# A change to a kernel

A Trainium2 kernel in raw Bass for eight cores. Each change is traced through the code before it is run; then its result is given, and at the end why.

## The inputs

From the reference program:

~~~python
kernel_name = 'mk_conv_preact_d2_conv_nhwc192_r2_f5de6b'
~~~

The reference program's inputs, by name, type and shape, before any split over the cores:

~~~text
x: float32 [16, 32, 32, 96]
L0_conv_Wq: float32 [96, 8, 32]
L0_conv_bq: float32 [8, 32]
L0_conv_Wk: float32 [98, 8, 32]
L0_conv_bk: float32 [8, 32]
L0_conv_Wv: float32 [98, 8, 32]
L0_conv_bv: float32 [8, 32]
L0_conv_Wo: float32 [8, 32, 96]
L0_conv_bo: float32 [96]
L1_conv_A: float32 [96, 96]
L1_conv_Bv: float32 [96]
L1_conv_Cv: float32 [96]
L1_conv_Dv: float32 [96]
L1_conv_res_scale: float32 [1]
~~~

## The kernel

This version passes the check below. Parts that the changes do not touch are left out, as marked.

~~~python
import concourse.bass as bass
from concourse import mybir
from contextlib import ExitStack
def after(eng, semaphore, count):
    if count > 0:
        eng.wait_ge(semaphore, count)
def scan_pieces(chunks, length, groups, ends_first):
    pieces, place, last = [], {}, length - 1
    def piece(name, powers, c0, c1, j, shift, src_j, *needs):
        place[name] = len(pieces)
        pieces.append((powers, c0, c1, j, shift, src_j, max([place[n] + 1 for n in needs], default=0)))
    def inside(c):
        return f"inside{next(n for n, (c0, c1) in enumerate(groups) if c0 <= c < c1)}.{last}"
    def end(c, powers):
        before = inside(0) if c == 1 else f"end{c - 1}"
# ... lines 16 to 33 left out
def conv_attention_scan(nc, ins, out, shape, heads, depth, groups):
    B, H, W, C = shape
    f32 = mybir.dt.float32
    ALU, ACT, AX = mybir.AluOpType, mybir.ActivationFunctionType, mybir.AxisListType
    P = 128
    N_TOK = H * W
    HP, WP = H + 2, W + 2
    BR, BC = 4, 8
    KR, KC = BR + 2, BC + 2
    NB, NQ, NK, KPAD = W // BC, BR * BC, KR * KC, 64
    STRIPS = H // BR
    SLOTS = B * STRIPS
    HG = heads // 2
    QC = NB * NQ
    CA = C + 3
    NSEQ = H + W + 2
    CHUNK = 4
# ... lines 51 to 53 left out
    NJ = N_TOK // P
    K_ROWS = [[(0, 6), (6, 8), (14, 10), (24, 10)], [(0, 10), (10, 12), (22, 12)]]
    VALUE_BUFS = 3
    V_ROWS, V_PAIRS = [(0, 12), (12, 24), (24, HP)], NB // 2
    V_KEYS = KC * max(r1 - r0 for r0, r1 in V_ROWS)
    WIN_SLOTS = [-1, 0, 3, 7, 8, 10]
    V_SLOTS = [0, 1, 1, 2, 4, 5, 7, 8, 9, 10, 11, 12]
# ... lines 61 to 64 left out
    y_v = out.rearrange("b h w c -> b (h w c)").rearrange("b (p n) -> b p n", p=P)
    PLACES = ("early", "mid", "late", "end")
    JOBS = {(-1, n): job for n, job in enumerate([("XT", 0, 0), ("XT", 0, 1), ("G1", 0), ("K", 0, 0, 0), ("K", 0, 0, 1)])}
    JOBS |= {(0, "early"): ("K", 0, 1, 0), (0, "mid"): ("K", 0, 1, 1), (1, "mid"): ("K", 0, 2, 0), (2, "early"): ("K", 0, 2, 1),
             (2, "end"): ("XT", 1, 0), (3, "early"): ("XT", 1, 1), (3, "late"): ("K", 0, 3, 0), (4, "early"): ("K", 0, 3, 1),
             (5, "mid"): ("G1", 1), (7, "early"): ("K", 1, 0, 0), (7, "mid"): ("K", 1, 0, 1),
# ... lines 71 to 95 stand in the diff
        wo = sb("wo", [P, 2, C])
        rows_in = sb("rows_in", [2, heads * depth + W + H])
        wv_rows, pos = rows_in[:, 0:heads * depth], rows_in[:, heads * depth:]
        wv_pos = sb("wv_pos", [P, 2, 2])
        drift = sb("drift", [2, C])
        lines = sb("lines", [C, W + H])
# ... lines 102 to 105 left out
        POWER = {1: A1, 2: A2, 3: A3, 4: A4}
        vecs = sb("vecs", [C, 5])
        bvec, cvec, dvec, res_vec, bovec = (vecs[:, n:n + 1] for n in range(5))
        drvec, minus_b = made_vecs[:, 0:1], made_vecs[:, 1:2]
        by_token = sb("by_token", [P, 2, NJ * C])
# ... lines 111 to 117 stand in the diff
        q_sb = sb("q_sb", [P, 2, 2, QC])
        DS = depth + 1
        v_tok = sb("v_tok", [P, 2, NB, 2, HG, DS])
        v_sb = sb("v_sb", [P, VALUE_BUFS, NB, 2, HG, DS])
        mx = sb("mx", [P, 2, heads])
        rsum = sb("rsum", [P, 2, heads])
        probs = sb("probs", [P, 2, heads, KPAD])
        pt_sb = sb("pt_sb", [P, 2, HG, NB, NQ])
# ... lines 126 to 128 left out
        STATS2 = 4
        stats2 = sb("stats2", [C, 2, STATS2, 6])
        gn2 = sb("gn2", [C, 2, 4])
# ... lines 132 to 138 left out
        gain = sb("gain", [C, 2, 2])
        direct = sb("direct", [C, 2, 2, H])
        weighed_lines = sb("weighed_lines", [C, 2, H])
# ... lines 142 to 151 stand in the diff
        def count(s, g):
            return s + 1 + (g or 0)
        def heads_of(g):
# ... lines 155 to 172 stand in the diff
        turned, ot_ready = sem("turned"), sem("ot_ready")
        projected, x1_ready, q_done, q_ready = (sem(n) for n in ("projected", "x1_ready", "q_done", "q_ready"))
        v_done, v_ready = sem("v_done"), sem("v_ready")
        win_ready = sem("win_ready")
        v_loaded = [sem(f"v_loaded{n}") for n in range(VALUE_BUFS)]
        xp_ready, res_ready, scale2 = (sem(n) for n in ("xp_ready", "res_ready", "scale2"))
        stats1_done, guarded1, rstd1 = (sem(n) for n in ("stats1_done", "guarded1", "rstd1"))
        stats2_done, averaged2, guarded2, rstd2 = (sem(n) for n in ("stats2_done", "averaged2", "guarded2", "rstd2"))
        members_made = sem("members_made")
        g2_done = sem("g2_done")
# ... lines 183 to 195 left out
        y_ready = [sem("y_ready0"), sem("y_ready1")]
        y_pool = sem("y_pool")
        out_done = [sem("out_done0"), sem("out_done1")]
# ... lines 199 to 213 stand in the diff
        def key_part(i, part, keys):
            r0, n = K_ROWS[i][part]
            return keys.rearrange("p (r w) -> p r w", w=WP)[:, r0:r0 + n, :]
        def key_bank(i, part, bank):
            n = K_ROWS[i][part][1]
            return bank[:, 0:n * WP].rearrange("p (r w) -> p r w", w=WP)
        def value_parts(s):
            i, n = divmod(s, STRIPS)
            parts = [(len(V_ROWS) * i + g, max(r0, BR * n), min(r1, BR * n + KR)) for g, (r0, r1) in enumerate(V_ROWS)]
            return [p for p in parts if p[1] < p[2]]
        def loads_of(s):
            return 16 * sum(2 * len(value_parts(n)) for n in range(s % VALUE_BUFS, s + 1, VALUE_BUFS))
        def groups_at(slot):
# ... lines 227 to 238 stand in the diff
            return state[:, i].rearrange("c a j n -> c (a j) n")[:, t0:t1, W:W + H]
        def diagonal(i, k):
            return state[:, i].rearrange("c a j n -> c (a j) n")[:, :, W + H + k]
        POOL_CHUNKS = [[(0, 4), (4, 8)], [(0, 2), (2, 4), (4, 6)]]
        DVE_CHUNKS = (6, 8)
        POOL_ROWS = H // 2
# ... lines 245 to 278 left out
        def _(sp):
            sp.dma_start(ident, ins["constants"][:, 0:P]).then_inc(norm_in, 16)
            half = slice(NJ // 2 * C, NJ * C)
# ... lines 282 to 289 stand in the diff
            sp.dma_start(by_token[:, 1, :], x_v[1]).then_inc(x_loaded, 16)
            sp.dma_start(xp[C:CA, 1, :], ins["pos_k"]).then_inc(pos_in[1], 16)
            def load_values(s):
                after(sp, pv_done, s - VALUE_BUFS + 1)
                for g, r0, r1 in value_parts(s):
                    sp.wait_ge(v_ready, V_PAIRS * (g + 1))
                    n, first = divmod(s, STRIPS)[1], V_ROWS[g % len(V_ROWS)][0]
                    dst, src = KC * (r0 - BR * n), KC * (r0 - first)
                    for e in range(2):
                        sp.dma_start(v_sb[KPAD * e + dst:KPAD * e + dst + KC * (r1 - r0), s % VALUE_BUFS, :, e].rearrange("k b j d -> k b (j d)"),
                                     v_tok[src:src + KC * (r1 - r0), g % 2, :, e].rearrange("k b j d -> k b (j d)")).then_inc(v_loaded[s % VALUE_BUFS], 16)
            sp.wait_ge(values_zeroed, 1)
            sp.wait_ge(ones_made, 1)
            for s in range(SLOTS):
                load_values(s)
            for i in range(2):
                for u in range(2):
                    sp.wait_ge(out_copied[i], u + 1)
                    half = slice(NJ // 2 * C * u, NJ // 2 * C * (u + 1))
                    sp.dma_start(y_v[i][:, half], by_token[:, i, half]).then_inc(stored, 16)
            sp.wait_ge(stored, 16 * 4)
        @block.tensor
        def _(pe):
            def scores(s):
# ... lines 314 to 344 stand in the diff
                g, pair = divmod(m, V_PAIRS)
                i, part = divmod(g, len(V_ROWS))
                r0, r1 = V_ROWS[part]
                after(pe, v_ready, m)
                pe.wait_ge(win_ready, g + 1)
                for t in range(2):
                    dst = v_ps[0:KC * (r1 - r0), heads * depth * t:heads * depth * (t + 1)].rearrange("k (e j d) -> k e j d", e=2, d=depth)
                    done = nc.tensor.matmul(dst, xw[:, g % 2, 2 * pair + t, 0:KC * (r1 - r0)], wv.rearrange("c (j e d) -> c e j d", e=2, d=depth),
                                            start=True, stop=True)
                done.then_inc(v_done, 1)
            def transposes(s, g=None):
# ... lines 356 to 362 stand in the diff
                done.then_inc(transposed, 1)
            def weighted(s, g=None):
                pe.wait_ge(v_loaded[s % VALUE_BUFS], loads_of(s))
# ... lines 366 to 389 stand in the diff
                        pe.wait_ge(ot_ready, s + 1 + half)
                    done = nc.tensor.matmul(proj_bank(s), wo[:, half, :], ot_sb[:, s % 2, half, :],
                                            start=(half == 0), stop=(half == 1))
                done.then_inc(projected, 1)
            def group_statistics(bank, stats):
                stats = stats[:, :, :].rearrange("c k n -> c (k n)")
                n = stats.shape[1]
                for m in range(MEMBERS):
                    done = nc.tensor.matmul(bank[0:C, n * m:n * m + n], members[:, m, :], stats, start=True, stop=True)
                return done
            def run_job(job):
                bank = BANK_OF.get(job, job_ps)
                if job[0] == "XT":
                    i, u = job[1:]
                    for j in range(NJ // 2):
                        jj = u * (NJ // 2) + j
                        done = nc.tensor.transpose(bank[0:C, P * j:P * j + P], by_token[:, i, C * jj:C * jj + C], ident)
                elif job[0] == "K":
                    _, i, part, hg = job
                    done = nc.tensor.matmul(key_bank(i, part, bank), wk[:, P * hg:P * hg + P], key_part(i, part, xp[:, i, :]), start=True, stop=True)
                else:
                    done = group_statistics(bank, stats1 if job[0] == "G1" else stats2[:, job[1]])
                done.then_inc(job_done, 1)
            def job_slot(s, where):
                job = JOBS.get((s, where))
# ... lines 415 to 427 stand in the diff
                    pe.wait_ge(stats1_done, 2 * (i + 1))
                elif job[0] == "G2":
                    pe.wait_ge(stats2_done, STATS2 * (i + 1))
                elif job[0] == "K":
                    pe.wait_ge(xp_ready, 2 * i + 2)
                run_job(job)
            def power_round(r):
                if r:
                    pe.wait_ge(power_made, r)
                else:
                    pe.wait_ge(scan_in, SCAN_IN)
                for n, (_, left, right) in enumerate(ROUNDS[r]):
                    dst = scan_ps[0:C, C * n:C * n + C]
                    if left is None:
                        done = nc.tensor.transpose(dst, powers[:, right, :], ident[0:C, 0:C])
# ... lines 443 to 445 left out
            def scan_product(i, p):
# ... lines 447 to 458 left out
                for j, power in enumerate(terms):
                    done = nc.tensor.matmul(scan_bank(i, p)[:, :, j, :], powers[:, POWER[power], :], state[:, i, c0 - shift:c1 - shift, src_j, :],
                                            start=True, stop=True)
                done.then_inc(scan_mm[i], 1)
            def out_transposes(i, u):
                pe.wait_ge(y_ready[i], u + 1)
                after(pe, y_pool, i * u)
                for j in range(NJ // 2):
                    done = nc.tensor.transpose(OUT_BANKS[i][u][:, C * j:C * j + C], y_cm[:, i, u * (NJ // 2) + j, :], ident[0:C, 0:C])
                done.then_inc(out_done[i], 1)
            def keep_busy(n, bank):
                for _ in range(n):
                    nc.tensor.matmul(bank[:, 0:P], blank[:, :], blank[:, :], start=True, stop=True)
            pe.wait_ge(blank_zeroed, 1)
            keep_busy(7, pt_ps)
            pe.wait_ge(norm_in, 16)
            for u in range(2):
# ... lines 476 to 488 stand in the diff
            for g in range(2):
                done = nc.tensor.matmul(scan_ps[0:2, 0:C], wv_pos[:, g, :], wo[:, g, :], start=(g == 0), stop=(g == 1))
            done.then_inc(drift_done, 1)
            keep_busy(1, pt_ps)
            pe.wait_ge(weights_in, 16)
            pe.wait_ge(pos_in[0], 16)
            pe.wait_ge(borders_zeroed, 1)
            pe.wait_ge(xp_ready, 1)
            run_job(("K", 0, 0, 0))
# ... lines 498 to 504 stand in the diff
                scores(s)
                for k in pieces_at(s, 1):
                    scan_product(0, k)
# ... lines 508 to 512 left out
                    weighted(s - 2)
                for k in pieces_at(s, 2):
                    scan_product(0, k)
# ... lines 516 to 521 stand in the diff
                for m in pairs_at(s)[-1:]:
                    values(m)
                if 1 <= s < LAST:
                    transposes(s - 1)
                for k in pieces_at(s, 3):
                    scan_product(0, k)
# ... lines 528 to 535 stand in the diff
                    turn(s - 2)
                job_slot(s, "end")
                if POWER_SLOT <= s < POWER_SLOT + len(ROUNDS):
                    power_round(s - POWER_SLOT)
            weighted(LAST - 1)
# ... lines 541 to 546 left out
            turn(LAST, 0)
            scan_product(0, next(rest))
            turn(LAST, 1)
            project(LAST - 1)
# ... lines 551 to 559 stand in the diff
            for u in range(2):
                out_transposes(0, u)
            keep_busy(6, scan_ps)
# ... lines 563 to 565 left out
        def _(act):
            def windows(g):
                i, part = divmod(g, len(V_ROWS))
                r0, r1 = V_ROWS[part]
# ... lines 570 to 572 left out
                src = bass.AP(tensor=first.tensor, offset=first.offset, ap=[first.ap[0], [BC, NB], [WP, r1 - r0], [1, KC]])
                nc.scalar.activation(xw[:, g % 2, :, 0:KC * (r1 - r0)].rearrange("p b (r w) -> p b r w", w=KC), src, ACT.Copy).then_inc(win_ready, 1)
            def exps(s, g=None):
                act.wait_ge(shifted, count(s, g))
                pr = probs[:, s % 2, heads_of(g), 0:NK]
                nc.scalar.activation(pr, pr, ACT.Exp, scale=SCALE).then_inc(exped, 1)
# ... lines 579 to 585 stand in the diff
                readers = [s for s in range(SLOTS) if g - 2 in [part[0] for part in value_parts(s)]]
                for s in readers[-VALUE_BUFS:]:
                    act.wait_ge(v_loaded[s % VALUE_BUFS], loads_of(s))
                act.wait_ge(v_done, m + 1)
                nc.scalar.activation(v_tok[0:n, g % 2, 2 * pair:2 * pair + 2].rearrange("k b e j d -> k (b e j) d")[:, :, 0:depth],
                                     v_ps[0:n, :].rearrange("k (h d) -> k h d", d=depth), ACT.Copy)\
                    .then_inc(v_ready, 1)
            def pt_copy(s, g=None):
                after(act, pv_done, s - 1)
                act.wait_ge(transposed, count(s, g))
# ... lines 596 to 598 left out
            def ot_copy(s, g=None):
                after(act, projected, s - 1)
                act.wait_ge(turned, count(s, g))
                h0, h1 = (0, 2) if g is None else (g, g + 1)
                nc.scalar.activation(ot_sb[:, s % 2, h0:h1].rearrange("p g q -> p (g q)"), ot_bank(g)[:, QC * h0:QC * h1], ACT.Copy).then_inc(ot_ready, 1)
            def drain_job(job):
                bank = BANK_OF.get(job, job_ps)
                act.wait_ge(job_done, done_at(job))
                if job[0] == "XT":
# ... lines 608 to 630 stand in the diff
                tokens = x1[:, i, :].rearrange("c (h w) -> c w h", w=W)
                nc.scalar.activation(rows(i, t0, t1), tokens[:, t0:t1], ACT.Identity, bias=b_bv[:, i, :], scale=s_bv[:, i, :])\
                    .then_inc(in_act[i], 1)
            def own_part(i):
                act.wait_ge(gain_ready, i + 1)
                nc.scalar.activation(own[:, i, :], x1[:, i, :], ACT.Identity, bias=gain[:, i, 1:2], scale=gain[:, i, 0:1]).then_inc(own_ready[i], 1)
            def weigh_down(i, c0, c1):
                act.wait_ge(scan_add[i], pieces_through(PIECES[i], c1 - 1))
                after(act, down_pool[0], i * len(POOL_CHUNKS[0]))
                dst = weighed[:, 0, chunk_rows(c0, c1)].rearrange("c (h w) -> c h w", w=W)
                nc.scalar.activation(dst, down(i, c0, c1), ACT.Copy, scale=cvec).then_inc(down_weighed[i], 1)
            def weigh_along(i, c0, c1):
                act.wait_ge(scan_add[i], len(PIECES[i]) if c1 == CHUNKS else pieces_through(PIECES[i], c1 - 1))
                after(act, y_ready[0], 2 * i)
                dst = weighed[:, 1, :].rearrange("c (h w) -> c h w", w=W)[:, :, CHUNK * c0:CHUNK * c1]
                nc.scalar.activation(dst, along(i, c0, c1), ACT.Copy, scale=cvec).then_inc(along_weighed[i], 1)
            def out_copy(i, u):
                act.wait_ge(out_done[i], u + 1)
                n = NJ // 2 * C
# ... lines 650 to 682 stand in the diff
                if s >= 3:
                    ot_copy(s - 3)
                if s == SCAN_FROM:
                    scan_inputs(0, 0, HALF)
                    scan_inputs(0, HALF, H)
# ... lines 688 to 727 left out
                    out_copy(i, u)
        @block.vector
# ... lines 730 to 737 stand in the diff
                after(dve, shifted, s - 1)
                nc.vector.tensor_reduce(mx[:, s % 2, heads_of(g)], probs[:, s % 2, heads_of(g), 0:NK], AX.X, ALU.max).then_inc(maxed, 1)
            def normalize_heads(s, g=None):
                order = "p (h d) -> p h d"
                by_heads = o_bank(g)[:, 0:heads * DS].rearrange(order, d=DS)[:, heads_of(g)]
                dve.wait_ge(pv_done, count(s, g))
                nc.vector.reciprocal(rsum[:, s % 2, heads_of(g)].unsqueeze(2), by_heads[:, :, depth:DS]).then_inc(recipd, 1)
                after(dve, turned, s - 1)
                dve.wait_ge(recipd, count(s, g))
                o_heads = by_heads[:, :, 0:depth]
                nc.vector.tensor_tensor(o_sb[:, s % 2, :].rearrange(order, d=depth)[:, heads_of(g)], o_heads,
                                        rsum[:, s % 2, heads_of(g)].unsqueeze(2).broadcast_to(list(o_heads.shape)), ALU.mult).then_inc(o_ready, 1)
# ... lines 750 to 759 left out
            def moments2(i, k):
                n = N_TOK // STATS2
                dve.wait_ge(x1_ready, STRIPS * i + (k + 1) * STRIPS // STATS2)
                nc.vector.bn_stats(stats2[:, i, k, :], x1[:, i, n * k:n * k + n]).then_inc(stats2_done, 1)
            def group_moments(gn, bank, parts, averaged, made):
                nc.vector.bn_aggr(gn[:, 0:2], bank[0:C, 0:MEMBERS * parts * 6]).then_inc(averaged[0], 1)
                dve.wait_ge(*averaged)
                nc.vector.tensor_scalar(gn[:, 2:3], gn[:, 1:2], EPS, None, ALU.add).then_inc(made, 1)
            def normalize(i, part):
                r0, r1 = NORM_ROWS[part]
                dve.wait_ge(rstd1, i + 1)
                nc.vector.tensor_scalar(xp_img[i][0:C, 1 + r0:1 + r1, 1:W + 1], x_cm[:, W * r0:W * r1].rearrange("c (h w) -> c h w", w=W),
                                        gn1[:, 0:1], gn1[:, 3:4], ALU.subtract, ALU.mult).then_inc(xp_ready, 1)
            def drain_keys(job):
# ... lines 774 to 794 stand in the diff
                dve.wait_ge(rstd2, i + 1)
                nc.vector.scalar_tensor_tensor(b_bv[:, i, :], gn[:, 3:4], minus_b, mean2[:, i, :], ALU.mult, ALU.mult)
                nc.vector.tensor_tensor(s_bv[:, i, :], gn[:, 3:4], bvec, ALU.mult)
                nc.vector.tensor_tensor(s_dr[:, i, :], gn[:, 3:4], drvec, ALU.mult).then_inc(scale2, 1)
# ... lines 799 to 803 left out
            def scan_sum(i, p):
                dve.wait_ge(scan_mm[i], p + 1)
                terms, c0, c1, j = PIECES[i][p][:4]
                dst = state[:, i, c0:c1, j:j + len(terms), :]
# ... lines 808 to 822 left out
            def add_down(i, c0, c1):
                dve.wait_ge(scan_add[i], pieces_through(PIECES[i], c1 - 1))
                dve.wait_ge(own_ready[i], 1)
                part = own[:, i, chunk_rows(c0, c1)].rearrange("c (h w) -> c h w", w=W)
                nc.vector.scalar_tensor_tensor(part, down(i, c0, c1), cvec, part, ALU.mult, ALU.add).then_inc(down_dve, 1)
            def finish(u):
                dve.wait_ge(lines_added[1], 2)
                dve.wait_ge(along_weighed[1], len(ALONG_CHUNKS[1]) - 1 + u)
                part = slice(0, H if u == 0 else POOL_ROWS)
                nc.vector.tensor_tensor(y_half(1, u)[:, part], half_of(weighed[:, 1, :], u)[:, part], half_of(own[:, 1, :], u)[:, part], ALU.add)\
                    .then_inc(y_ready[1], 1)
            def power_copy(r):
                dve.wait_ge(power_done, r + 1)
                first, n = ROUNDS[r][0][0], len(ROUNDS[r])
# ... lines 837 to 858 stand in the diff
                for p in pieces_at(s, 0):
# ... lines 860 to 866 stand in the diff
                    dve.wait_ge(borders_zeroed, 2)
                    normalize(1, 0)
# ... lines 869 to 899 left out
                if s == 4:
                    nc.vector.tensor_tensor(drvec, dvec, res_vec, ALU.add)
                    nc.vector.tensor_scalar(minus_b, bvec, -1.0, None, ALU.mult).then_inc(dr_made, 1)
# ... lines 903 to 910 left out
            add_residual(LAST - 1)
            add_residual(LAST)
# ... lines 913 to 919 stand in the diff
                scan_inputs(1, CHUNK * c0, CHUNK * c1)
                if n == 0:
                    nc.vector.tensor_scalar(diagonal(1, 1), x1[:, 1, LINES[1]], mean2[:, 1, :], s_bv[:, 1, :], ALU.subtract, ALU.mult)\
# ... lines 923 to 935 left out
        def _(pool):
# ... lines 937 to 958 left out
            def add_lines(source):
                for k, line in enumerate(LINES):
                    nc.gpsimd.tensor_tensor(own[:, 0, line], own[:, 0, line], source[:, k, :], ALU.add).then_inc(lines_added[0], 1)
            def finish(u):
                pool.wait_ge(along_weighed[0], len(ALONG_CHUNKS[0]))
                pool.wait_ge(lines_added[0], 4)
# ... lines 965 to 978 stand in the diff
            nc.gpsimd.memset(xp[0:C, 1, :], 0.0).then_inc(borders_zeroed, 1)
            nc.gpsimd.memset(v_tok[:, :, :, :, :, depth:DS], 1.0).then_inc(ones_made, 1)
            nc.gpsimd.memset(v_sb[:, :, :, :, :, :], 0.0).then_inc(values_zeroed, 1)
            shift(0)
            pool.wait_ge(lines_made, 1)
            of_columns, of_rows = lines[:, 0:W].unsqueeze(1), lines[:, W:W + H].unsqueeze(2)
            nc.gpsimd.tensor_tensor(fixed[:, :].rearrange("c (h w) -> c h w", w=W), of_columns.broadcast_to([C, H, W]),
                                    of_rows.broadcast_to([C, H, W]), ALU.add).then_inc(fixed_made, 1)
            pool.wait_ge(fixed_made, 1)
            for s in range(1, SLOTS):
                for g in halves(s):
# ... lines 990 to 998 stand in the diff
                if s == 6:
                    residual(1)
                if s == LAST:
# ... lines 1002 to 1004 left out
                if s == NORM2_SLOT + 1:
                    pool.wait_ge(guarded2, 1)
# ... lines 1007 to 1009 left out
            pool.wait_ge(guarded2, 2)
# ... lines 1011 to 1036 left out
    mask = _np.full((br * bc, pad), -1e30)
    mask[:, :kr * kc] = _np.where(near.reshape(br * bc, kr * kc), 0, -1e30)
    rows, cols = _np.meshgrid(_np.arange(-1, h + 1) - (h - 1) / 2, _np.arange(-1, w + 1) - (w - 1) / 2, indexing="ij")
# ... lines 1040 to 1053 left out
    heads, depth = given["L0_conv_bq"].shape
# ... lines 1055 to 1059 left out
    wv, wo = given["L0_conv_Wv"].reshape(-1, hd), given["L0_conv_Wo"].reshape(2, hd // 2, c)
# ... lines 1061 to 1076 left out
~~~

## The check

Each version is built for the chip and then run in the instruction-level simulator with its race detector on. The run must end, and the outputs must be finite and agree with the reference within bounds. A version can fail by a data race, a semaphore race, a deadlock, NaN or inf, wrong values, a read of memory that it has not written, or a refusal by the build. The simulator fills memory that was never written with NaN and refuses most reads of bytes that still belong to an earlier tile.

## Change 1, to the kernel above

~~~diff
--- before.py
+++ after.py
@@ -71,25 +71,24 @@
              (8, "early"): ("K", 1, 1, 0), (8, "mid"): ("K", 1, 1, 1), (10, "early"): ("K", 1, 2, 0), (10, "mid"): ("K", 1, 2, 1),
              (11, "early"): ("G2", 0)}
     ORDER = sorted(JOBS, key=lambda at: (at[0], PLACES.index(at[1]) if at[0] >= 0 else at[1]))
-    def drains(job):
-        if job[:3] == ("K", 0, 0):
-            return 0
-        return 2 if job[0] == "K" else 1
+    def drained_by_act(job):
+        return job[0] == "XT" or (job[0] == "K" and job[3] == 0)
     def done_at(job):
         return [JOBS[at] for at in ORDER].index(job) + 1
-    def drained_at(job, this=1):
-        return sum(drains(JOBS[at]) for at in ORDER[:done_at(job) - 1 + this])
+    def drains_to(job):
+        return sum(drained_by_act(JOBS[at]) == drained_by_act(job) for at in ORDER[:done_at(job)])
     ctx = ExitStack()
     with ctx:
         def sb(name, dims, dt=f32):
             return ctx.enter_context(nc.sbuf_tensor(name, dims, dt))
-        def pb(name):
-            return ctx.enter_context(nc.psum_tensor(name, [P, 512], f32))
+        def pb(name, banks=1):
+            return ctx.enter_context(nc.psum_tensor(name, [P, 512 * banks], f32))
         def sem(name):
             return ctx.enter_context(nc.semaphore(name))
         fixed_in = sb("fixed_in", [P, P + KPAD])
         ident = fixed_in[:, 0:P]
         members = sb("members", [C, MEMBERS, C])
+        parity = sb("parity", [P, 2])
         mask = fixed_in[:, P:P + NK].unsqueeze(1).broadcast_to([P, heads, NK])
         weights = sb("weights", [CA, 3, heads * depth])
         wk, wq, wv = (weights[:, n, :] for n in range(3))
@@ -111,7 +110,7 @@
         x_cm = sb("x_cm", [C, N_TOK])
         xp = sb("xp", [CA, 2, HP * WP])
         x_res = sb("x_res", [C, 2, N_TOK])
-        k_bd = sb("k_bd", [P, 2, 2, HG, HP * WP])
+        k_bd = sb("k_bd", [P, 2, 2, 2, HP * WP])
         stats1 = sb("stats1", [C, 2, 6])
         gn1 = sb("gn1", [C, 4])
         xw = sb("xw", [CA, 2, NB, V_KEYS])
@@ -142,10 +141,11 @@
         own = sb("own", [C, 2, N_TOK])
         weighed = sb("weighed", [C, 2, N_TOK])
         y_cm = sb("y_cm", [C, 2, NJ, P])
-        score_ps, pt_ps, o_ps, ot_ps, scan_ps, qo_ps, v_ps, job_ps = (
-            pb(n) for n in ("score_ps", "pt_ps", "o_ps", "ot_ps", "scan_ps", "qo_ps", "v_ps", "job_ps"))
-        SCAN_BANKS = [[scan_ps], [v_ps, score_ps, ot_ps]]
-        OUT_BANKS = [[job_ps, pt_ps], [qo_ps, o_ps]]
+        score_ps = pb("score_ps", 2)
+        score_banks = [score_ps[:, 0:512], score_ps[:, 512:1024]]
+        pt_ps, op_ps, qt_ps, scan_ps, v_ps, job_ps = (pb(n) for n in ("pt_ps", "op_ps", "qt_ps", "scan_ps", "v_ps", "job_ps"))
+        SCAN_BANKS = [[scan_ps], [v_ps, score_banks[0], qt_ps, score_banks[1]]]
+        OUT_BANKS = [[job_ps, pt_ps], [qt_ps, op_ps]]
         LAST = SLOTS - 1
         def halves(s):
             return (0, 1) if s == LAST else (None,)
@@ -155,18 +155,22 @@
             return slice(0, heads) if g is None else slice(HG * g, HG * g + HG)
         def pairs_of(g):
             return range(HG) if g is None else range(HG // 2 * g, HG // 2 * (g + 1))
-        def score_bank(g):
-            return v_ps if g == 1 else score_ps
+        def scores_of(g):
+            banks = score_ps[:, :].rearrange("p (r h k) -> p r h k", r=2, k=KPAD)[:, :, 0:HG, 0:NK]
+            return banks if g is None else banks[:, g:g + 1]
+        def by_bank(ap, g):
+            n = 2 if g is None else 1
+            return ap.rearrange("p (r h) k -> p r h k", r=n)
         def pt_bank(g):
             return job_ps if g == 1 else pt_ps
         def o_bank(g):
-            return o_ps if g is None else score_bank(g)
+            return op_ps if g is None else score_banks[g]
         def ot_bank(g):
-            return ot_ps if g is None else pt_bank(g)
+            return qt_ps[:, 2 * QC:4 * QC] if g is None else pt_bank(g)
         def proj_bank(s):
-            return o_ps[0:C, 0:QC] if s == LAST else qo_ps[0:C, 2 * QC:3 * QC]
+            return v_ps[0:C, 0:QC] if s in (LAST - 2, LAST) else op_ps[0:C, 3 * QC:4 * QC]
         NORM_ROWS = [(0, 2 * BR + 1), (2 * BR + 1, H)]
-        BANK_OF = {("XT", 0, 1): score_ps, ("K", 0, 0, 1): pt_ps, ("K", 0, 1, 1): scan_ps} | {("K", 1, part, 1): scan_ps for part in range(len(K_ROWS[1]))}
+        BANK_OF = {("XT", 0, 1): score_banks[0], ("K", 0, 0, 1): pt_ps, ("K", 0, 1, 1): scan_ps} | {("K", 1, part, 1): scan_ps for part in range(len(K_ROWS[1]))}
         masked, scored, maxed, shifted, exped, recipd = (sem(n) for n in ("masked", "scored", "maxed", "shifted", "exped", "recipd"))
         ones_made = sem("ones_made")
         transposed, pt_ready, pv_done, o_ready = (sem(n) for n in ("transposed", "pt_ready", "pv_done", "o_ready"))
@@ -199,15 +203,14 @@
         out_copied = [sem("out_copied0"), sem("out_copied1")]
         stored = sem("stored")
         power_done, power_made = sem("power_done"), sem("power_made")
-        first_keys = [sem("first_keys0"), sem("first_keys1")]
-        job_done, job_drained = sem("job_done"), sem("job_drained")
+        job_done, act_drained, dve_drained = sem("job_done"), sem("act_drained"), sem("dve_drained")
+        parity_made = sem("parity_made")
         x_halves, x_loaded = [sem("x_halves0"), sem("x_halves1")], sem("x_loaded")
         norm_in, mask_in, weights_in, drift_in, scan_in = (sem(n) for n in ("norm_in", "mask_in", "weights_in", "drift_in", "scan_in"))
         pos_in = [sem("pos_in0"), sem("pos_in1")]
         values_zeroed, pads_zeroed, borders_zeroed = (sem(n) for n in ("values_zeroed", "pads_zeroed", "borders_zeroed"))
         blank_zeroed = sem("blank_zeroed")
-        DRIFT_IN, SCAN_IN = 32, 32
-        keys_zeroed = [sem("keys_zeroed0"), sem("keys_zeroed1")]
+        DRIFT_IN, SCAN_IN = 80, 32
         drift_done, drift_made, lines_made, fixed_made = (sem(n) for n in ("drift_done", "drift_made", "lines_made", "fixed_made"))
         dr_made = sem("dr_made")
         xp_img = [xp[:, i, :].rearrange("p (h w) -> p h w", w=WP) for i in range(2)]
@@ -227,12 +230,12 @@
             return [g for g in range(len(WIN_SLOTS)) if WIN_SLOTS[g] == slot]
         def pairs_at(slot):
             return [m for m in range(len(V_SLOTS)) if V_SLOTS[m] == slot]
-        def act_heads(job):
-            if job == ("K", 0, 1, 1):
-                return HG - 1
-            return HG // 2 if job[1] == 0 else HG - 1 - job[3]
+        def drained(job):
+            return act_drained if drained_by_act(job) else dve_drained
         def by_head(scores):
             return scores.rearrange("p (h k) -> p h k", k=KPAD)
+        def pair_at(j):
+            return 2 * (j % 2) + j // 2
         def columns(i, t0, t1):
             return state[:, i].rearrange("c a j n -> c (a j) n")[:, t0:t1, 0:W]
         def rows(i, t0, t1):
@@ -282,8 +285,12 @@
             sp.dma_start(by_token[:, 0, half], x_v[0][:, half]).then_inc(x_halves[1], 16)
             sp.dma_start(weights[:, :, :].rearrange("c k n -> c (k n)"), ins["weights"]).then_inc(weights_in, 16)
             sp.dma_start(xp[C:CA, 0, :], ins["pos_k"]).then_inc(pos_in[0], 16)
-            sp.dma_start(rows_in[:, :], ins["rows"]).then_inc(drift_in, 16)
-            sp.dma_start(wo[:, :, :].rearrange("p g c -> p (g c)"), ins["wo"]).then_inc(drift_in, 16)
+            for r in range(2):
+                sp.dma_start(wv_rows[:, P * r:P * r + P].rearrange("c (g n) -> c g n", g=2), ins["rows"][:, 0:heads * depth].rearrange("c (g r n) -> c r g n", g=2, r=2)[:, r])\
+                    .then_inc(drift_in, 16)
+            sp.dma_start(pos, ins["rows"][:, heads * depth:]).then_inc(drift_in, 16)
+            for hg in range(2):
+                sp.dma_start(wo[2 * depth * hg:2 * depth * (hg + 1)], ins["wo"].rearrange("(r n) (g c) -> n g r c", r=2, g=2)[:, hg]).then_inc(drift_in, 16)
             sp.dma_start(fixed_in[:, P:], ins["constants"][:, P:]).then_inc(mask_in, 16)
             sp.dma_start(vecs[:, :], ins["vectors"]).then_inc(scan_in, 16)
             sp.dma_start(powers[:, A1, :], ins["A"]).then_inc(scan_in, 16)
@@ -314,31 +321,25 @@
                 i, n = divmod(s, STRIPS)
                 pe.wait_ge(q_ready, s + 1)
                 after(pe, masked, s)
-                if s == LAST:
-                    pe.wait_ge(v_ready, len(V_SLOTS))
                 needed = next(p for p, (r0, rows_) in enumerate(K_ROWS[i]) if BR * n + KR <= r0 + rows_)
-                pe.wait_ge(job_drained, drained_at(("K", i, needed, 1)))
                 for hg in range(2):
-                    if s == 0:
-                        pe.wait_ge(first_keys[hg], 2)
-                    for b in range(NB):
-                        keys = k_bd[:, i, hg].rearrange("p h (r w) -> p h r w", w=WP)
-                        keys = keys[:, :, BR * n:BR * n + KR, BC * b:BC * b + KC]
-                        bank = score_bank(hg) if s == LAST else score_ps
-                        dst = bank[NQ * b:NQ * b + NQ, 256 * hg:256 * hg + 256]
-                        dst = by_head(dst)[:, :, 0:NK].rearrange("p h (r w) -> p h r w", w=KC)
-                        done = nc.tensor.matmul(dst, q_sb[:, s % 2, hg, NQ * b:NQ * b + NQ], keys, start=True, stop=True)
-                    if hg in halves(s):
-                        done.then_inc(scored, 1)
-                if s != LAST:
-                    done.then_inc(scored, 1)
+                    pe.wait_ge(drained(("K", i, needed, hg)), drains_to(("K", i, needed, hg)))
+                    for r in range(2):
+                        part = slice(2 * depth * r, 2 * depth * (r + 1))
+                        for b in range(NB):
+                            keys = k_bd[part, i, hg].rearrange("p h (r w) -> p h r w", w=WP)
+                            keys = keys[:, :, BR * n:BR * n + KR, BC * b:BC * b + KC]
+                            dst = score_banks[r][NQ * b:NQ * b + NQ, 2 * KPAD * hg:2 * KPAD * (hg + 1)]
+                            dst = by_head(dst)[:, :, 0:NK].rearrange("p h (r w) -> p h r w", w=KC)
+                            done = nc.tensor.matmul(dst, q_sb[part, s % 2, hg, NQ * b:NQ * b + NQ], keys, start=True, stop=True)
+                done.then_inc(scored, 1)
             def queries(s):
                 i, n = divmod(s, STRIPS)
-                after(pe, x1_ready, s - 4)
+                after(pe, ot_ready, s - 3)
                 pe.wait_ge(xp_ready, 2 * i + (1 if n < 2 else 2))
                 src = xp_img[i][:, 1 + BR * n:1 + BR * n + BR, 1:W + 1].rearrange("p r (b c) -> p b r c", c=BC)
                 for hg in range(2):
-                    dst = qo_ps[:, QC * hg:QC * hg + QC].rearrange("p (b r c) -> p b r c", b=NB, c=BC)
+                    dst = qt_ps[:, QC * hg:QC * hg + QC].rearrange("p (b r c) -> p b r c", b=NB, c=BC)
                     done = nc.tensor.matmul(dst, wq[:, P * hg:P * hg + P], src, start=True, stop=True)
                 done.then_inc(q_done, 1)
             def values(m):
@@ -356,7 +357,7 @@
                 pe.wait_ge(exped, count(s, g))
                 after(pe, pt_ready, s)
                 if g == 1:
-                    pe.wait_ge(job_drained, drained_at(JOBS[ORDER[-1]]))
+                    pe.wait_ge(drained(JOBS[ORDER[-1]]), drains_to(JOBS[ORDER[-1]]))
                 for j in pairs_of(g):
                     src = probs[:, s % 2, 2 * j:2 * j + 2, :].rearrange("p h k -> p (h k)")
                     done = nc.tensor.transpose(pt_bank(g)[:, P * j:P * j + P], src, ident)
@@ -366,24 +367,29 @@
                 pe.wait_ge(pt_ready, count(s, g))
                 if g is None:
                     after(pe, o_ready, s)
+                    after(pe, x1_ready, min(s, LAST - 2) - 1)
                 else:
                     pe.wait_ge(masked, count(s, g))
                 for j in pairs_of(g):
                     for b in range(NB):
                         done = nc.tensor.matmul(o_bank(g)[NQ * b:NQ * b + NQ, 2 * DS * j:2 * DS * (j + 1)],
-                                                pt_sb[:, s % 2, j, b, :], v_sb[:, s % VALUE_BUFS, b, :, j, :], start=True, stop=True)
+                                                pt_sb[:, s % 2, j, b, :], v_sb[:, s % VALUE_BUFS, b, :, pair_at(j), :], start=True, stop=True)
                 done.then_inc(pv_done, 1)
             def turn(s, g=None):
                 pe.wait_ge(o_ready, count(s, g))
                 if g is None:
                     after(pe, ot_ready, s)
+                    pe.wait_ge(q_ready, min(s + 4, SLOTS))
                 for half in range(2) if g is None else [g]:
                     done = nc.tensor.transpose(ot_bank(g)[:, QC * half:QC * half + QC], o_sb[:, s % 2, P * half:P * half + P], ident)
                 done.then_inc(turned, 1)
             def project(s):
-                pe.wait_ge(q_ready, min(s + 5, SLOTS))
-                after(pe, x1_ready, s if s != LAST else 0)
-                if s == LAST:
+                after(pe, x1_ready, s if s != LAST else LAST - 1)
+                if s < LAST - 2:
+                    pe.wait_ge(o_ready, s + 2)
+                if s == LAST - 2:
+                    pe.wait_ge(v_ready, len(V_SLOTS))
+                if s == LAST - 1:
                     pe.wait_ge(o_ready, LAST)
                 for half in range(2):
                     if half in halves(s) or half == 0:
@@ -415,13 +421,12 @@
                 if job is None:
                     return
                 i = job[1]
-                if job[0] == "K" and i == 1 and job[3] == 1:
-                    pe.wait_ge(job_drained, drained_at(("K", 1, job[2], 0), 0))
+                bank = BANK_OF.get(job, job_ps)
+                before = [JOBS[at] for at in ORDER[:done_at(job) - 1] if BANK_OF.get(JOBS[at], job_ps) is bank]
+                if before:
+                    pe.wait_ge(drained(before[-1]), drains_to(before[-1]))
+                if i == 1 and bank is scan_ps:
                     pe.wait_ge(power_made, len(ROUNDS))
-                elif job[:2] != ("K", 0):
-                    pe.wait_ge(job_drained, drained_at(job, 0))
-                elif job[2] >= 2:
-                    pe.wait_ge(job_drained, drained_at(job, 0))
                 if job[0] == "XT":
                     pe.wait_ge(x_loaded, 16)
                 elif job[0] == "G1":
@@ -476,13 +481,13 @@
                 pe.wait_ge(x_halves[u], 16)
                 run_job(("XT", 0, u))
             keep_busy(2, pt_ps)
-            pe.wait_ge(job_drained, 1)
+            pe.wait_ge(act_drained, drains_to(("XT", 0, 0)))
             pe.wait_ge(members_made, 1)
             pe.wait_ge(stats1_done, 2)
             run_job(("G1", 0))
             pe.wait_ge(drift_in, DRIFT_IN)
             for g in range(2):
-                done = nc.tensor.transpose((o_ps, ot_ps)[g][:, 0:2], wv_rows[:, P * g:P * g + P], ident[0:2, 0:2])
+                done = nc.tensor.transpose((op_ps, qt_ps)[g][:, 0:2], wv_rows[:, P * g:P * g + P], ident[0:2, 0:2])
             done.then_inc(drift_done, 1)
             keep_busy(2, pt_ps)
             pe.wait_ge(drift_made, 1)
@@ -498,7 +503,7 @@
             queries(0)
             run_job(("K", 0, 0, 1))
             pe.wait_ge(drift_made, 2)
-            nc.tensor.matmul(ot_ps[0:C, 0:W + H], drift[:, :], pos[:, :], start=True, stop=True).then_inc(drift_done, 1)
+            nc.tensor.matmul(op_ps[0:C, 0:W + H], drift[:, :], pos[:, :], start=True, stop=True).then_inc(drift_done, 1)
             for s in range(SLOTS):
                 for k in pieces_at(s, 0):
                     scan_product(0, k)
@@ -516,6 +521,7 @@
                 if s + 1 < SLOTS:
                     queries(s + 1)
                 if s == 2:
+                    pe.wait_ge(lines_made, 1)
                     weighted(0)
                 job_slot(s, "early")
                 job_slot(s, "mid")
@@ -528,8 +534,6 @@
                 if s >= 3:
                     project(s - 3)
                 job_slot(s, "late")
-                if s == 2:
-                    pe.wait_ge(lines_made, 1)
                 if s == LAST:
                     transposes(s, 0)
                 if s >= 2:
@@ -551,9 +555,9 @@
             project(LAST)
             scan_product(0, next(rest))
             pe.wait_ge(stats2_done, 2 * STATS2)
-            group_statistics(ot_ps, stats2[:, 1]).then_inc(g2_done, 1)
+            group_statistics(op_ps, stats2[:, 1]).then_inc(g2_done, 1)
             scan_product(0, next(rest))
-            keep_busy(4, qo_ps)
+            keep_busy(4, job_ps)
             scan_product(0, next(rest))
             for p in range(len(PIECES[1])):
                 scan_product(1, p)
@@ -579,7 +583,7 @@
             def q_copy(s):
                 after(act, scored, s - 1)
                 act.wait_ge(q_done, s + 1)
-                nc.scalar.activation(q_sb[:, s % 2].rearrange("p g q -> p (g q)"), qo_ps[:, 0:2 * QC], ACT.Copy).then_inc(q_ready, 1)
+                nc.scalar.activation(q_sb[:, s % 2].rearrange("p g q -> p (g q)"), qt_ps[:, 0:2 * QC], ACT.Copy).then_inc(q_ready, 1)
             def v_copy(m):
                 g, pair = divmod(m, V_PAIRS)
                 n = KC * (V_ROWS[g % len(V_ROWS)][1] - V_ROWS[g % len(V_ROWS)][0])
@@ -608,23 +612,19 @@
                     u = job[2]
                     dst = x_cm[:, :].rearrange("c (p j) -> c p j", j=NJ)[:, :, u * (NJ // 2):(u + 1) * (NJ // 2)]
                     src = bank[0:C, :].rearrange("c (j p) -> c p j", p=P)
-                    nc.scalar.activation(dst, src, ACT.Copy).then_inc(job_drained, 1)
+                    nc.scalar.activation(dst, src, ACT.Copy).then_inc(act_drained, 1)
                 else:
                     _, i, part, hg = job
-                    drained = first_keys[hg] if job[:3] == ("K", 0, 0) else job_drained
-                    for h in range(act_heads(job)):
-                        rows_ = slice(depth * h, depth * h + depth)
-                        done = nc.scalar.activation(key_part(i, part, k_bd[rows_, i, hg, h, :]), key_bank(i, part, bank[rows_]), ACT.Copy)
-                    done.then_inc(drained, 1)
+                    for e in range(2):
+                        done = nc.scalar.activation(key_part(i, part, k_bd[:, i, hg, e, :]), key_bank(i, part, bank), ACT.Copy, scale=parity[:, e:e + 1])
+                    done.then_inc(act_drained, 1)
             def job_slot(s, where):
                 job = JOBS.get((s, where), ("none",))
-                if job[0] not in ("XT", "K"):
+                if job[0] not in ("XT", "K") or not drained_by_act(job):
                     return
                 if job == ("XT", 1, 0):
                     act.wait_ge(xp_ready, 2)
                     act.wait_ge(res_ready, 1)
-                if job == ("K", 1, 0, 0):
-                    act.wait_ge(keys_zeroed[1], 4)
                 drain_job(job)
             def scan_inputs(i, t0, t1):
                 act.wait_ge(scale2, i + 1)
@@ -650,33 +650,28 @@
                 nc.scalar.activation(by_token[:, i, u * n:u * n + n], OUT_BANKS[i][u][:, 0:n], ACT.Copy).then_inc(out_copied[i], 1)
             half = slice(0, NJ // 2 * C)
             act.dma_start(by_token[:, 0, half], x_v[0][:, half]).then_inc(x_halves[0], 16)
-            act.wait_ge(pads_zeroed, 2)
-            zero = probs[:, 0, 0, 0:1]
-            nc.scalar.activation(k_bd[:, 0, 1, 2:4].rearrange("p h n -> p (h n)"), zero.broadcast_to([P, 2 * HP * WP]), ACT.Copy)\
-                .then_inc(keys_zeroed[0], 1)
             act.wait_ge(stats1_done, 1)
             drain_job(("XT", 0, 0))
             act.wait_ge(stats1_done, 2)
             drain_job(("XT", 0, 1))
             act.wait_ge(drift_done, 1)
             for g in range(2):
-                done = nc.scalar.activation(wv_pos[:, g, :], (o_ps, ot_ps)[g][:, 0:2], ACT.Copy)
+                done = nc.scalar.activation(wv_pos[:, g, :], (op_ps, qt_ps)[g][:, 0:2], ACT.Copy)
             done.then_inc(drift_made, 1)
             act.wait_ge(drift_done, 2)
             nc.scalar.activation(drift[:, :], scan_ps[0:2, 0:C], ACT.Copy, scale=-1.0).then_inc(drift_made, 1)
             act.wait_ge(pos_in[0], 16)
             act.wait_ge(borders_zeroed, 1)
-            act.wait_ge(keys_zeroed[0], 4)
+            act.wait_ge(parity_made, 1)
             drain_job(("K", 0, 0, 0))
             q_copy(0)
-            drain_job(("K", 0, 0, 1))
             windows(0)
             act.wait_ge(pos_in[1], 16)
             act.wait_ge(borders_zeroed, 2)
             act.wait_ge(scan_in, SCAN_IN)
             act.wait_ge(drift_done, 3)
-            nc.scalar.activation(lines[:, 0:W], ot_ps[0:C, 0:W], ACT.Identity, bias=bovec)
-            nc.scalar.activation(lines[:, W:W + H], ot_ps[0:C, W:W + H], ACT.Copy).then_inc(lines_made, 1)
+            nc.scalar.activation(lines[:, 0:W], op_ps[0:C, 0:W], ACT.Identity, bias=bovec)
+            nc.scalar.activation(lines[:, W:W + H], op_ps[0:C, W:W + H], ACT.Copy).then_inc(lines_made, 1)
             for s in range(SLOTS):
                 for g in groups_at(s):
                     windows(g)
@@ -730,8 +725,8 @@
         def _(dve):
             def add_mask(s, g=None):
                 after(dve, transposed, s - 1)
-                dve.wait_ge(scored, count(s, g))
-                nc.vector.tensor_tensor(probs[:, s % 2, heads_of(g), 0:NK], by_head(score_bank(g))[:, heads_of(g), 0:NK], mask[:, heads_of(g)], ALU.add)\
+                dve.wait_ge(scored, s + 1)
+                nc.vector.tensor_tensor(by_bank(probs[:, s % 2, heads_of(g), 0:NK], g), scores_of(g), by_bank(mask[:, heads_of(g)], g), ALU.add)\
                     .then_inc(masked, 1)
             def maxima(s, g=None):
                 dve.wait_ge(masked, count(s, g))
@@ -774,21 +769,18 @@
                 _, i, part, hg = job
                 bank = BANK_OF.get(job, job_ps)
                 dve.wait_ge(job_done, done_at(job))
-                drained = first_keys[hg] if job[:3] == ("K", 0, 0) else job_drained
-                for h in range(act_heads(job), HG):
-                    rows_ = slice(depth * h, depth * h + depth)
-                    done = nc.vector.tensor_copy(key_part(i, part, k_bd[rows_, i, hg, h, :]), key_bank(i, part, bank[rows_]))
-                done.then_inc(drained, 1)
+                r0, n = K_ROWS[i][part]
+                dst = k_bd[:, i, hg, :, WP * r0:WP * (r0 + n)]
+                nc.vector.tensor_tensor(dst, bank[:, 0:WP * n].unsqueeze(1).broadcast_to([P, 2, WP * n]),
+                                        parity[:, :].unsqueeze(2).broadcast_to([P, 2, WP * n]), ALU.mult).then_inc(dve_drained, 1)
             def job_slot(s, where):
                 job = JOBS.get((s, where), ("none",))
-                if job[0] == "K":
-                    if job == ("K", 1, 0, 0):
-                        dve.wait_ge(keys_zeroed[1], 4)
+                if job[0] == "K" and not drained_by_act(job):
                     drain_keys(job)
                 elif job[0] in ("G1", "G2"):
                     dve.wait_ge(job_done, done_at(job))
                     gn, parts, made = (gn1, 2, guarded1) if job[0] == "G1" else (gn2[:, job[1], :], STATS2, guarded2)
-                    group_moments(gn, job_ps, parts, (job_drained, drained_at(job)), made)
+                    group_moments(gn, job_ps, parts, (dve_drained, drains_to(job)), made)
             def scales(i):
                 gn = gn2[:, i, :]
                 dve.wait_ge(dr_made, 1)
@@ -837,22 +829,21 @@
                 assert [x[0] for x in ROUNDS[r]] == list(range(first, first + n))
                 nc.vector.tensor_copy(powers[:, first:first + n, :].rearrange("c k n -> c (k n)"), scan_ps[0:C, 0:C * n]).then_inc(power_made, 1)
             nc.vector.memset(blank[:, :], 0.0).then_inc(blank_zeroed, 1)
-            nc.vector.memset(k_bd[:, 0, 0, 0:3], 0.0).then_inc(keys_zeroed[0], 1)
             dve.wait_ge(norm_in, 16)
+            nc.vector.tensor_reduce(parity[:, :], ident.rearrange("p (a e d) -> p e a d", e=2, d=depth), AX.XY, ALU.add).then_inc(parity_made, 1)
             of_group = ident[0:C, 0:C].rearrange("p (g m) -> p m g", m=MEMBERS).unsqueeze(3)
             nc.vector.tensor_copy(members[:, :, :].rearrange("p m (g k) -> p m g k", k=MEMBERS),
                                   of_group.broadcast_to([C, MEMBERS, groups, MEMBERS])).then_inc(members_made, 1)
-            for u, bank in enumerate((job_ps, score_ps)):
+            for u, bank in enumerate((job_ps, score_banks[0])):
                 dve.wait_ge(job_done, u + 1)
                 nc.vector.bn_stats(stats1[:, u, :], bank[0:C, :]).then_inc(stats1_done, 1)
-            dve.wait_ge(job_drained, drained_at(("XT", 0, 1)))
+            dve.wait_ge(act_drained, drains_to(("XT", 0, 1)))
             dve.wait_ge(job_done, done_at(("G1", 0)))
-            group_moments(gn1, job_ps, 2, (job_drained, drained_at(("G1", 0))), guarded1)
+            group_moments(gn1, job_ps, 2, (dve_drained, drains_to(("G1", 0))), guarded1)
             dve.wait_ge(borders_zeroed, 1)
             normalize(0, 0)
             normalize(0, 1)
-            dve.wait_ge(keys_zeroed[0], 4)
-            drain_keys(("K", 0, 0, 0))
+            dve.wait_ge(parity_made, 1)
             drain_keys(("K", 0, 0, 1))
             dve.wait_ge(mask_in, 16)
             for s in range(SLOTS):
@@ -860,7 +851,7 @@
                     scan_sum(0, p)
                 if s in (4, 5):
                     u = s - 4
-                    dve.wait_ge(job_drained, drained_at(("XT", 1, u)))
+                    dve.wait_ge(act_drained, drains_to(("XT", 1, u)))
                     nc.vector.bn_stats(stats1[:, u, :], x_cm[:, :].rearrange("c (p j) -> c p j", j=NJ)[:, :, NJ // 2 * u:NJ // 2 * (u + 1)])\
                         .then_inc(stats1_done, 1)
                 if s == 6:
@@ -913,7 +904,7 @@
             moments2(1, 3)
             scan_sum(0, next(rest))
             dve.wait_ge(g2_done, 1)
-            group_moments(gn2[:, 1, :], ot_ps, STATS2, (averaged2, 1), guarded2)
+            group_moments(gn2[:, 1, :], op_ps, STATS2, (averaged2, 1), guarded2)
             scan_sum(0, next(rest))
             scales(1)
             for n, (c0, c1) in enumerate(SCAN_GROUPS):
@@ -965,14 +956,11 @@
                 nc.gpsimd.tensor_tensor(y_half(0, u), half_of(weighed[:, 1, :], u), half_of(own[:, 0, :], u), ALU.add).then_inc(y_ready[0], 1)
             def residual(i):
                 if i == 1:
-                    pool.wait_ge(job_drained, drained_at(("XT", 1, 1)))
+                    pool.wait_ge(act_drained, drains_to(("XT", 1, 1)))
                 nc.gpsimd.tensor_tensor(x_res[:, i, :], x_cm[:, :], fixed[:, :], ALU.add).then_inc(res_ready, 1)
             nc.gpsimd.memset(minus_half[:, :], -0.5).then_inc(pads_zeroed, 1)
             nc.gpsimd.memset(probs[:, :, :, :], 0.0).then_inc(pads_zeroed, 1)
-            nc.gpsimd.memset(k_bd[:, 0, 1, 0:2], 0.0).then_inc(keys_zeroed[0], 1)
             nc.gpsimd.memset(xp[0:C, 0, :], 0.0).then_inc(borders_zeroed, 1)
-            nc.gpsimd.memset(k_bd[:, 0, 0, 3:4], 0.0).then_inc(keys_zeroed[0], 1)
-            KEYS1_ZEROED_AT = [2, 3, 4, 6]
             pool.wait_ge(pads_zeroed, PADS)
             pool.wait_ge(guarded1, 1)
             inverse_root(gn1, rstd1)
@@ -990,9 +978,6 @@
                     shift(s, g)
                 if s == 1:
                     residual(0)
-                if s in KEYS1_ZEROED_AT:
-                    n = KEYS1_ZEROED_AT.index(s)
-                    nc.gpsimd.memset(k_bd[:, 1, n // 2, 2 * (n % 2):2 * (n % 2) + 2], 0.0).then_inc(keys_zeroed[1], 1)
                 if s == 5:
                     pool.wait_ge(guarded1, 2)
                     inverse_root(gn1, rstd1)
~~~

### Trace

1. Hunks in order.
- Job counting: `job_drained` and `first_keys` become `act_drained` and `dve_drained`, through `drained_by_act` and `drains_to`.
- `k_bd` shrinks from 4 head planes to 2, and `parity` is new.
- PSUM: `score_ps` takes two banks. `op_ps` holds o and proj, `qt_ps` holds q and turned o. `v_ps` takes proj of 13 and 15.
- SCAN/OUT banks, `scores_of`, `by_bank`, `o_bank`, `ot_bank`, `proj_bank` change.
- `DRIFT_IN` is 80, with permuting DMAs.
- `scores` splits over r, and the waits of `queries`, `weighted`, `turn` and `project` change.
- `job_slot` guards, startup drains, `add_mask`, `drain_keys` change, and all `keys_zeroed` memsets and waits go.

2. Sizes: the loops fit heads 8, depth 32, HG 4, NB 4, NQ 32, QC 128, WP 34, SLOTS 16, LAST 15. PSUM banks: 2 + 6 (`pt, op, qt, scan, v, job`) = 8, exactly the space. `k_bd` falls from 16·1156·4 = 73984 to 36992 bytes per partition, so SBUF shrinks.

3. Is the head order consistent? Matmul (hg, r) contracts partitions 64r..64r+63 and writes bank r, columns 128hg, planes e = 0, 1. New head index is 4r + 2hg + e; the old one was 4hg + 2r + e. `by_bank` splits 8 heads as r=2, h=4, which matches `scores_of`. The new pair j = 2r + hg needs the old pair 2hg + r; `2 * (j % 2) + j // 2` gives j=1→2, j=2→1, j=3→3. `wo` row 64hg+n, plane r, is loaded from source row 64r+n, group hg. `wv_rows` block r is filled with (g, n) of that r. All agree. The DMAs on `drift_in` are 2 + 1 + 2 = 5, so 80.

4. Does `parity` select correctly? The reduce over a and d of `ident` as (a e d), a=2, gives 1 where (p//32)%2 == e. DVE waits `norm_in` first. ACT waits `parity_made` before K000 and DVE before K001. In r=0, plane 0 keeps rows 0–31 and plane 1 rows 32–63, so each plane is one head. Planes are fully written, zeros included (34·12 = 408 columns at most), so the lost memsets leave no NaN.

5. Operand rules. The scores matmul has a stationary [64, 32] at partition 0 or 64 and an output at 32b. The PSUM page forbids two row tiles in one bank × quadrant at once; here r picks the bank, so the row tiles part. `add_mask` reads 3 free dims over two banks, and the advanced-details page allows a multi-bank read. Only one PSUM input enters each tensor_tensor. `scale=parity[:, e:e + 1]` on a Copy has the form of `scale=cvec`, a per-partition pointer, which the ScalarE page allows.

6. Drain counts. ACT: XT00=1, XT01=2, K000=3, K010=4. DVE: G1=1, K001=2, K011=3. Each job increments once on one engine. scores(0) waits act 3 and dve 2; scores(1) waits act 4 and dve 3. Bank reuse: K010 in `job_ps` waits K000, K021 waits K020 (act), XT10 waits K021 (dve), G1(1) waits K031, G2 waits K120. K121 in `scan_ps` is drained by DVE before G2's moments, whose wait on `dve_drained` counts it; image 0's scan inputs follow from those. That closes `scan_ps`.

7. Did a removed wait order the `probs` memset against `add_mask`? DVE still waits `borders_zeroed` 1, a later Pool memset, and `rstd1`, which Pool produces after `pads_zeroed, PADS`. Ordered still.

8. Startup banks. `qt_ps[:, 0:2]` is read by ACT before `drift_made` 1, which PE waits before queries(0). `op_ps` lines are read before `lines_made`, and weighted(0) waits for that.

9. `qt_ps` in the loop. In slot s, queries(s+1) waits `ot_ready` s−2, and turns so far reach s−3: exact. turn(s−2) waits `q_ready` s+2, which is q_copy(s+1): exact. Could ACT block on q_copy(s+1) ahead of ot_copy(s−3)? The line after `windows(g)` is `if s >= 3: ot_copy(s - 3)`, so ot_copy comes first and no cycle forms. For s=15, min(17,16)=16 is reachable.

10. `op_ps` in the loop. o uses columns 0..263, proj 384..511. weighted(s') follows project(s'−2) and waits `x1_ready` s'−1: exact for s' up to 13. project(s) for s<13 waits `o_ready` s+2, which covers normalize(s+1).
At s'=14 the wait is min(14,13)−1 = 12, but project(12) in slot 15 also used `op_ps`, and its reader gives count 13. Is weighted(14) unordered with add_residual(12)? If DVE issues add_residual(12) before normalize_heads(14), nothing printed orders them. If it issues it after, `pv_done` 15 puts that read behind weighted(14), the columns are disjoint, and a wait for 13 would have been a cycle. The DVE order at the end is left out (lines 903 to 910). The special cap fits the second order, but this stays open.

11. Tail. project(13) goes to `v_ps` after `v_ready` 12. project(14) waits `x1_ready` 14 and `o_ready` 15. project(15) into `v_ps` waits `x1_ready` 14, so add_residual(13) is over. weighted(15, g) writes score bank g after `masked` 16+g. `scored` now totals 16 and `add_mask` waits s+1. The second statistics in `op_ps` wait `stats2_done` 8, hence x1_ready 16. `keep_busy(4, job_ps)` follows project(15), which waited `ot_ready` 17, so ACT has left `job_ps`.

12. Scan of image 1 has four banks: v, score 0, qt, score 1. All their readers precede the second statistics by the waits of step 11. The reuse wait in `scan_product` is left out, and whether it follows the list length is not visible. Out transposes into `qt_ps` and `op_ps` depend on results of the scan and of G2.

13. Weighing. Layout, parity, counts and bank guards all close. The riskiest access is weighted(14) into `op_ps` beside the read of project(12). It is closed only by `pv_done`, through normalize_heads(14), if DVE keeps that order. Failing that, the fault would be a bank conflict. The forecast is a pass, with that reservation.

Verdict before the run: it passes the check (chance of passing: 69 in 100).

### Result

The version failed with a data race.

~~~text
PsumBankConflict: PSUM bank conflict (core 0): DVE READ(op_ps) and the earlier PE WRITE(op_ps) both use PSUM bank 3, partitions 0-31, and nothing orders them: the earlier instruction is PE instruction #736 and engine DVE is only synchronized with PE instructions through #727.
Prior Instruction I-1234 :  PE Matmult out=[dt.float32@op_ps_set+66:[[512, 32], [1, 66]]] in=[dt.float32@v_sb_set+2178:[[3168, 128], [132, 2], [1, 33]], dt.float32@pt_sb_set+128:[[1024, 128], [1, 32]]] start_tensor_calc=True stop_tensor_calc=True tile_size=(128, 32) tile_position=(0, 0) 
Current Instruction I-2059 : DVE TensorTensor wait:S[projected]>=13 out=[dt.float32@x1_set+1536:[[2048, 96], [8, 4], [32, 4], [1, 8]]] in=[dt.float32@op_ps_set+384:[[512, 96], [1, 128]], dt.float32@x_res_set+1536:[[2048, 96], [8, 4], [32, 4], [1, 8]]] op=AluOpType.add  update:S[x1_ready]++1
~~~

## Trying a fix

Step 10 found it: `op_ps_set+66` is pair 1 of `weighted(14)`, PE #736, and the read at 384 is `add_residual(12)`. The cap `min(s, LAST - 2) - 1` stops at `x1_ready` 12. The repair needs 13; DVE knowing PE only through #727, `project(12)`, excludes the feared cycle.

~~~diff
--- before.py
+++ after.py
@@ -368,5 +368,5 @@
                 if g is None:
                     after(pe, o_ready, s)
-                    after(pe, x1_ready, min(s, LAST - 2) - 1)
+                    after(pe, x1_ready, s - 1)
                 else:
                     pe.wait_ge(masked, count(s, g))
~~~

The thirteenth `x1_ready` increment comes from the very read that collided, so `weighted(14)` now starts after it. Every earlier slot keeps its count. The read needs only `project(12)`, which PE issues before the new wait, so no deadlock should form. The main risk is a second fault hidden behind this one in the tail, likeliest in the bank reuse of `scan_product`, whose waits are left out. Chance of passing: 84 in 100.

The patched version passed the check.

The pass confirms that a wait for `x1_ready` 13 in `weighted(14)` orders the colliding pair and closes no cycle, and no second fault showed in the tail. The patch cures the fault and leaves the waits of slots 0 to 13 as they were. PE now holds `weighted(14)`, and what follows it on its queue, until the residual of slot 12 has been read. The patched version was not run on a chip.

## Why change 1 failed

The deciding rule is the PSUM page's, in the Trainium skill: accesses by two engines to one bank and quadrant must be ordered, disjoint columns included. Before the change, o was in `o_ps` and all projections but the last were in `qo_ps`, so these two accesses met in no bank. A chip is exposed too: if the two overlap in time, the page gives `PSUM_COLLISION`, status 1004 and wrong read data. That was not run.

The trace in hindsight. Step 10 found the exact pair and the shortfall of one, then let it go: "The special cap fits the second order". Step 13 repeated it: "It is closed only by `pv_done`". Step 10 trusted the cap's deliberate look, and step 13 leaned on a DVE order that no printed line showed. Step 13's "bank guards all close" was false for this pair. The claim that "a wait for 13 would have been a cycle" held only for an assumed DVE order, and the patched version waits for 13.

Printed lines pointed the other way. For every slot from 2 to 13, `weighted(s)` waits for `x1_ready` s − 1, so DVE must run the residual of s − 2 before normalizing slot s, or the kernel would hang. Carried on to slot 14, that puts the residual of 12 before `normalize_heads(14)`, leaving `pv_done` 15 no help. `project(12)` waits for `o_ready` 14, so `weighted(14)`'s own `o_ready` wait adds nothing after it.

To carry over. When a reader-done wait on a shared PSUM bank is capped for the last slots, compute the capped count at each capped slot against the last reader's count, and accept another semaphore as cover only where the reader engine's order is shown, taking the order that the uncapped slots force as the first guess.
